# A change to a kernel

A Trainium2 kernel in raw Bass. Each change is traced through the code before it is run; then its result is given, and at the end why.

## The inputs

From the reference program:

~~~python
kernel_name = 'mk_prb_d1_jaxref_r8_d7edf2'
_drawn_inputs = setup_inputs
def setup_inputs(seed: int=0):
    np.random.seed(seed)
    _w = jnp.asarray
    def _L0_attn_setup():
        import jax, jax.numpy as jnp
        import numpy as np
        B, S, E, H = (2, 256, 256, 16)
        D = E // H
        NEG = -1e+30
        def alibi_slopes(n_heads):
            return jnp.asarray(2.0 ** (-8.0 * np.arange(1, n_heads + 1) / n_heads), dtype=jnp.float32)
        key = jax.random.key(seed)
        ks = jax.random.split(key, 5)
        sc = 0.02
        return {'x': jax.random.normal(ks[0], (B, S, E), dtype=jnp.float32), 'Wq': jax.random.normal(ks[1], (E, E), dtype=jnp.float32) * sc, 'Wk': jax.random.normal(ks[2], (E, E), dtype=jnp.float32) * sc, 'Wv': jax.random.normal(ks[3], (E, E), dtype=jnp.float32) * sc, 'Wo': jax.random.normal(ks[4], (E, E), dtype=jnp.float32) * sc, 'bo': jnp.zeros((E,), dtype=jnp.float32)}
    _L0_attn_in = _L0_attn_setup()
    def _L0_ffn_setup():
        import jax, jax.numpy as jnp
        import numpy as np
        TOP_K = 2
        key = jax.random.key(seed)
        ks = jax.random.split(key, 4)
        G, S, F, E, H = (4, 256, 256, 8, 256)
        return {'x': jax.random.normal(ks[0], (G, S, F), dtype=jnp.float32), 'router_logits': jax.random.normal(ks[1], (F, E), dtype=jnp.float32) * 0.02, 'gating_einsum': jax.random.normal(ks[2], (E, 2, H, F), dtype=jnp.float32) * 0.02, 'linear': jax.random.normal(ks[3], (E, H, F), dtype=jnp.float32) * 0.02, 'per_expert_scale': jnp.ones((E,), dtype=jnp.float32), 'router_scale': jnp.ones((F,), dtype=jnp.float32)}
    _L0_ffn_in = _L0_ffn_setup()
    _d = {'L0_attn_x': _L0_attn_in['x'], 'L0_attn_Wq': _L0_attn_in['Wq'], 'L0_attn_Wk': _L0_attn_in['Wk'], 'L0_attn_Wv': _L0_attn_in['Wv'], 'L0_attn_Wo': _L0_attn_in['Wo'], 'L0_attn_bo': _L0_attn_in['bo'], 'L0_ffn_router_logits': _L0_ffn_in['router_logits'], 'L0_ffn_gating_einsum': _L0_ffn_in['gating_einsum'], 'L0_ffn_linear': _L0_ffn_in['linear'], 'L0_ffn_per_expert_scale': _L0_ffn_in['per_expert_scale'], 'L0_ffn_router_scale': _L0_ffn_in['router_scale']}
    _x0 = _d['L0_attn_x']
    _d['L0_attn_x'] = jax.random.normal(jax.random.fold_in(jax.random.key(seed), 1), (4, 1024, 256), dtype=_x0.dtype)
    del _x0
    return _d
def setup_inputs(seed=0):
    import zlib
    import numpy as np
    out = dict(_drawn_inputs(seed))
    spreads = {'L0_attn_bo': (0.0, 0.1),
     'L0_ffn_per_expert_scale': (1.0, 0.6),
     'L0_ffn_router_scale': (1.0, 0.6)}
    factors = {'L0_attn_Wq': 8.0,
     'L0_attn_Wk': 8.0,
     'L0_attn_Wv': 3.573,
     'L0_attn_Wo': 3.581,
     'L0_ffn_router_logits': 5.078,
     'L0_ffn_gating_einsum': 4.379,
     'L0_ffn_linear': 4.382}
    for name, (base, spread) in spreads.items():
        noise = np.random.default_rng([zlib.crc32(name.encode()), seed]).standard_normal(out[name].shape)
        drawn = base * np.exp(spread * noise) if base else spread * noise
        out[name] = jnp.asarray(drawn.astype(out[name].dtype))
    for name, factor in factors.items():
        out[name] = (out[name] * factor).astype(out[name].dtype)
    return out
~~~

## The kernel

This version passes the check below. Parts that the changes do not touch are left out, as marked.

~~~python
from contextlib import ExitStack
import concourse.bass as bass
from concourse import mybir
import math
import numpy as np
P = 128
F32 = mybir.dt.float32
BF16 = mybir.dt.bfloat16
I32 = mybir.dt.int32
U32 = mybir.dt.uint32
U16 = mybir.dt.uint16
ALU = mybir.AluOpType
# ... lines 13 to 24 left out
XR = 4
NST = (2 * TOK + NE * (P - 1)) // P
LN_EPS, RMS_EPS = 1e-5, 1e-6
# ... lines 28 to 49 left out
DIAG = [[c for c, kt, q0, _ in u if q0 == kt * P] for u in UNITS]
MASKED = [sum(map(len, DIAG[:u])) for u in range(NU + 1)]
def pv_pieces(u):
# ... lines 53 to 55 left out
    diagonal = [(c, kt, q0, P) for c, kt, q0, _ in unit if q0 == kt * P]
# ... lines 57 to 67 left out
PV_AT = [[] for _ in range(PAIRS)]
# ... lines 69 to 88 left out
SOFTMAX_AT = (1, 5)
MAP_FROM = 5
MAP_UNITS = (6, 7, 8, 9)
def item_orders():
    seq = [(0, k) for k in range(NI - 1)] + [(1, 0), (1, 1), (0, NI - 1)] + [(1, k) for k in range(2, LEAD)]
    for t in range(B * NQ):
        for p, pair in enumerate(PAIR_ITEMS):
            seq += [COUNTS] * ((t, p) == COUNT_AT) + [(t + j, k) for j, k in pair if t + j < B * NQ]
    return {item: n for n, item in enumerate(item for item in seq if item[1] != NI - 1)}
ITEM_NO = item_orders()
EARLY = {(3, place): (0, k) for k, place in enumerate((3, 4, 6))}
EARLY |= {(4 + i, place): (0, 3 + 5 * i + k) for i in range(3) for k, place in enumerate((1, 2, 3, 4, 6))}
EARLY |= {(7, 1 + k): (1, k) for k in range(LEAD)}
N_EARLY = NI - 1 + LEAD
ROWS_AT = {(2, q): (0, (2 * q, 2 * q + 1)) for q in range(3)} | {(4 + k, 1): (1, (2 * k, 2 * k + 1)) for k in range(3)}
assert [ITEM_NO[item] for _, item in sorted(EARLY.items())] == list(range(N_EARLY))
ALONE = ITEM_NO[EARLY[7, 5]]
def max_slot(n):
    return 0 if n < ALONE else (n - ALONE + 1) % 2
def score_slots():
    p, = [p for p, pair in enumerate(PAIR_ITEMS) if (1, NI - 1) in pair]
    seq = [("T", 0)] + [("S", 0, h) for h in range(4)]
    for n in range(1, B * NQ * NU):
        t, j = (n - 1) // NU, (n - 1) % NU + 1
        for h in range(4):
            seq.append(("S", n, h))
            if p // 2 + 1 == j and 2 * (p % 2) == h and t + 1 < B * NQ:
                seq.append(("T", t + 1))
    return seq, {user: i for i, user in enumerate(seq)}
SCORE_SEQ, SCORE_AT = score_slots()
def score_buffers():
    spread = SCORE_AT["S", NU * (B * NQ - 1) + 1, 0]
    buffer, was, last = {}, {}, {}
    for i, user in enumerate(SCORE_SEQ):
        k = i - spread
        if i == 0:
            buffer[user], was[user] = SRING + 2, None
            continue
        buffer[user] = (i - 1) % SRING if k < 0 else SRING + k % 7 if k % 7 < 4 else (spread - 1 + k % 7 - 4) % SRING
        was[user] = last.get(buffer[user])
        last[buffer[user]] = user
    return buffer, was
SCORE_BUF, SCORE_WAS = score_buffers()
T_UNIT, T_HEAD = next((n, h) for (_, n, h), after in zip(SCORE_SEQ[1:], SCORE_SEQ[2:]) if after == ("T", 1))
def head_buffers(nc, ctx, stacks):
    sem = lambda name: ctx.enter_context(nc.semaphore(name))
    return {
        "qs": [stacks[0:ROWS, i, 0] for i in range(NQ)],
        "ks": [stacks[0:ROWS, i, 1] for i in range(NQ)],
        "stack_in": [sem(f"stack_in{i}") for i in range(NQ)],
        "const_in": sem("const_in"),
    }
STACK_DMAS = 2 * len(Q_PART)
def load_rows(sp, scratch, heads, b, hq, products):
    parts_of = scratch["qk"][hq]
    for r in products:
        for side, dst, part in ((0, heads["qs"][hq], Q_PART[r]), (1, heads["ks"][hq], K_PART[r])):
            src = parts_of[part, 4 * HD * side:4 * HD * (side + 1), S * b:S * (b + 1)]
            sp.dma_start(dst[r:R_ALIBI:len(Q_PART), :, :], src.rearrange("(h d) t -> d h t", d=HD)).then_inc(heads["stack_in"][hq], 16)
def load_quad(sp, scratch, heads, b, hq):
    load_rows(sp, scratch, heads, b, hq, range(len(Q_PART)))
class Room:
    def __init__(self, buffer):
        self.words, self.at = buffer, 0
    def __call__(self, shape, dt=F32):
        n = math.prod(shape[1:]) // (2 if dt is BF16 else 1)
        part = self.words[0:shape[0], self.at:self.at + n]
        self.at += n
        if dt is not F32:
            part = part.bitcast(dt)
        dims = "abcde"[:len(shape) - 1]
        return part.rearrange(f"p ({' '.join(dims)}) -> p {' '.join(dims)}", **dict(zip(dims, shape[1:])))
def project(nc, ctx, ins, scratch, keep, heads, ahead):
    sem = lambda name: ctx.enter_context(nc.semaphore(name))
    ident, mhalf, vals = keep["ident"], keep["mhalf"], keep["vals"]
    sums = lambda first, end: Room(keep["ctxT"][:, first:end].rearrange("p t s -> p (t s)"))
    in_probs = Room(keep["probs"][:, :, :, :].rearrange("p a h c -> p (a h c)"))
    parts = sums(0, 3)([P, NQ, 3, CH], BF16)
    small = sums(3, 4)
    w_vr = small([P, DH, D + NE])
# ... lines 169 to 175 stand in the diff
    xT = in_probs([P, 2, DH, CH])
    xn = in_probs([P, 2, 4, D])
    x_in = keep["x_in"]
    tpsum = keep["mpsum"][:, 1].rearrange("p (h c) -> p h c", h=DH)
    qkpsum = keep["spsum"]
    vpsum = [keep["spsum"][:, 2], keep["cpsum"]]
    weights_in = sem("weights_in")
    unused_set = sem("unused_set")
    mask_set = sem("mask_set")
    const_set = sem("const_set")
    rweight_set = sem("rweight_set")
# ... lines 187 to 192 stand in the diff
    dve_step = sem("dve_step")
    pool_step = sem("pool_step")
    mv_ready = sem("mv_ready")
    rstd_ready = sem("rstd_ready")
    rms_ready = sem("rms_norm_ready")
    xn_ready = sem("xn_ready")
    tp_ready = sem("tp_ready")
    xT0_ready = sem("xT0_ready")
    xT1_ready = sem("xT1_ready")
    qk_ready = sem("qk_ready")
    p1_ready = sem("p1_ready")
    rest_ready = sem("rest_ready")
    p2_ready = sem("p2_ready")
    p3_ready = sem("p3_ready")
# ... lines 207 to 222 stand in the diff
        sp.dma_start(w_vr[:, :, D:D + NE], ins["w_r"]).then_inc(weights_in, 16)
        sp.dma_start(rscale[:, :], ins["router_scale"]).then_inc(weights_in, 16)
        sp.dma_start(w_qk[:, :, :, :], ins["w_qk"]).then_inc(weights_in, 16)
        for i in range(1, XR):
            sp.dma_start(x_in[:, i], x_rows[i]).then_inc(x_loaded[i], 16)
        def stores(c, par, load):
            sp.wait_ge(xn_ready, c + 1)
            sp.dma_start(xn_rows[ds(c, 1)].rearrange("a p t d -> (a p) t d"), xn[:, par]).then_inc(x_stored[par], 16)
            if load:
                sp.dma_start(x_in[:, c % XR], x_rows[c + XR]).then_inc(x_loaded[c % XR], 16)
            for q in range(NQ):
                sp.wait_ge(p3_ready, 4 * c + q + 1 + RING)
                sp.dma_start(scratch["qk"][q].rearrange("a p t -> p a t")[:, :, ds(CH * c, CH)],
                             parts[:, q]).then_inc(parts_stored[q], 16)
                if (c, q) == (NC - 1, 1):
                    ahead["maxima_rows"](sp, 0, 0)
                if (c, q) == (2, 0):
                    for j in range(NQ):
                        sp.wait_ge(parts_stored[j], 16 + 16 * 2)
                if (c, q) in ROWS_AT:
                    load_rows(sp, scratch, heads, 0, *ROWS_AT[c, q])
        sp.wait_ge(unused_set, 2)
        sp.dma_start(scratch["map"].rearrange("(p s) c -> p (s c)", p=P), unused[:, :, :].rearrange("p s c -> p (s c)")).then_inc(map_stored, 16)
        sp.dma_start(keep["escale"][:, :], ins["expert_scale"].partition_broadcast(P)).then_inc(map_stored, 16)
        for q in range(NQ):
            sp.dma_start(heads["qs"][q][R_ALIBI:R_MAX, :, :], ins["c_q"][q]).then_inc(heads["const_in"], 16)
            sp.dma_start(heads["ks"][q][R_ALIBI:ROWS, :, :], ins["c_k"]).then_inc(heads["const_in"], 16)
        for c in range(NC):
            stores(c, c % 2, c + XR < NC)
    def on_gpsimd(pool):
        pool.sem_inc(p3_ready, RING)
        pool.memset(ident[:, :], 0.0).then_inc(pool_step, 1)
        pool.memset(mhalf[:, :], -0.5).then_inc(const_set, 1)
        pool.wait_ge(pool_step, 1)
        pool.affine_select(out=ident[:, :], in_=ident[:, :], compare_op=ALU.not_equal, fill=1.0,
                           base=0, pattern=[[-1, P]], channel_multiplier=1).then_inc(const_set, 1)
# ... lines 259 to 272 stand in the diff
            pool.tensor_tensor(msq[:, par], rsq[:, par], mv[:, par, :, 1], ALU.mult).then_inc(pool_step, 1)
            pool.wait_ge(pool_step, k + 3)
            pool.tensor_scalar(msqe[:, par], msq[:, par], RMS_EPS, None, ALU.add).then_inc(pool_step, 1)
            pool.wait_ge(pool_step, k + 4)
            pool.tensor_tensor(rms[:, par], msqe[:, par], mhalf[:, 0:4], ALU.pow).then_inc(pool_step, 1)
            pool.wait_ge(pool_step, k + 5)
            if c >= 2:
                pool.wait_ge(v_taken, 4 * (c - 1) + RING)
            pool.tensor_scalar(rscaled[:, par], rms[:, par], float(D) ** -0.5, None, ALU.mult).then_inc(rms_ready, 1)
        pool.iota(unused[:, :, 0], pattern=[[0, NST]], base=0, channel_multiplier=1).then_inc(unused_set, 1)
        pool.iota(unused[:, :, 1], pattern=[[1, NST]], base=2 * TOK, channel_multiplier=NST).then_inc(unused_set, 1)
        for c in range(2):
            rstds(c, c)
        def body(c, par, nxt, i):
            if not nxt:
                ahead["split_maxima"](pool, 0)
            for q in range(NQ):
                pool.wait_ge(p2_ready, 4 * c + q + 1)
                pool.tensor_tensor(parts[:, q, 2], rest[:, q % 2], parts[:, q, 1], ALU.subtract).then_inc(p3_ready, 1)
            if c + 2 < NC:
                rstds(c + 2, par)
        mask = keep["mask"]
        pool.memset(mask[:, :], 0.0).then_inc(mask_set, 1)
        pool.wait_ge(mask_set, 1)
        pool.affine_select(out=mask[:, :], in_=mask[:, :], compare_op=ALU.is_ge, fill=NEG,
                           base=S - P, pattern=[[-1, S]], channel_multiplier=1).then_inc(mask_set, 1)
        early = keep["route"]
        pool.iota(early["rank_of"], pattern=[[-1, NE]], base=NE, channel_multiplier=0, allow_small_or_imprecise_dtypes=True).then_inc(mask_set, 1)
        pool.iota(early["tile_no"], pattern=[[1, NST], [0, NE]], base=0, channel_multiplier=0, allow_small_or_imprecise_dtypes=True).then_inc(mask_set, 1)
        pool.memset(early["reset"], 1.0).then_inc(mask_set, 1)
        pool.memset(early["ones"], 1.0).then_inc(mask_set, 1)
        pool.wait_ge(mask_set, 6)
        pool.memset(early["reset"][:, :, 0:1], 0.0).then_inc(mask_set, 1)
        pool.affine_select(out=early["tri"], in_=early["ones"], compare_op=ALU.is_gt, fill=0.0,
                           base=0, pattern=[[1, P]], channel_multiplier=-1).then_inc(mask_set, 1)
        for k in range(2):
            for c in range(2):
                pool.iota(keep["entries"][:, k, :, c], pattern=[[P, NT]], base=k * c * TOK, channel_multiplier=1).then_inc(mask_set, 1)
        chunks(pool, body)
        pool.wait_ge(mask_set, 12)
    def on_vector(dve):
        dve.sem_inc(rest_ready, RING)
        dve.sem_inc(ahead["m_taken"], ahead["RING"])
        def scale_router():
            dve.wait_ge(weights_in, 64)
            for dh in range(DH):
                last = dve.tensor_scalar(w_vr[:, dh, D:D + NE], w_vr[:, dh, D:D + NE], rscale[:, dh:dh + 1], None, ALU.mult)
            last.then_inc(rweight_set, 1)
        def early(c, place):
            if (c, place) in EARLY:
                t, k = EARLY[c, place]
                if ITEM_NO[t, k] == 0:
                    dve.wait_ge(mask_set, 12)
                ahead["max_item"](dve, t, t, k)
# ... lines 327 to 334 stand in the diff
            dve.sem_inc(passed, 1)
            for t in range(4):
                last = dve.bn_aggr(mv[:, par, t], stats[:, par, t])
            last.then_inc(mv_ready, 1)
        def normalise(c, par, i):
            dve.wait_ge(mv_ready, c + 1)
            dve.wait_ge(rstd_ready, c + 1)
            dve.wait_ge(x_stored[par], 16 * (i + 1))
            for t in range(4):
                last = dve.tensor_scalar(xn[:, par, t], x_in[:, c % XR, t], mv[:, par, t, 0:1],
                                         rstd[:, par, t:t + 1], ALU.subtract, ALU.mult)
            last.then_inc(xn_ready, 1)
        statistics(0, 0)
        normalise(0, 0, 0)
        scale_router()
        statistics(1, 1)
        def body(c, par, nxt, i):
            if nxt:
                normalise(c + 1, 1 - par, i + par)
            for q in range(NQ):
                n = 4 * c + q
                early(c, 1 + q)
                dve.wait_ge(p1_ready, n + 1)
                dve.wait_ge(p3_ready, n + 1)
                dve.tensor_tensor(rest[:, q % 2], qkpsum[:, q % 2], parts[:, q, 0], ALU.subtract).then_inc(rest_ready, 1)
            if c + 2 < NC:
                statistics(c + 2, par)
            for place in range(5, 9):
                early(c, place)
        chunks(dve, body)
    def on_scalar(act):
        act.sem_inc(v_taken, RING)
        def evacuate(c, par, dh):
            act.wait_ge(tp_ready, 2 * c + 1 + dh)
            act.activation(xT[:, par, dh], tpsum[:, dh], ACT.Copy).then_inc((xT0_ready, xT1_ready)[dh], 1)
        def first_part(c, q):
            act.wait_ge(qk_ready, 4 * c + q + 1)
            act.wait_ge(parts_stored[q], 16 * (c + 1))
            act.activation(parts[:, q, 0], qkpsum[:, q % 2], ACT.Copy).then_inc(p1_ready, 1)
        def second_part(c, q):
            act.wait_ge(rest_ready, 4 * c + q + 1 + RING)
            act.activation(parts[:, q, 1], rest[:, q % 2], ACT.Copy).then_inc(p2_ready, 1)
        for dh in range(DH):
            evacuate(0, 0, dh)
        act.wait_ge(ones_set, B)
        def body(c, par, nxt, i):
            first_part(c, 0)
            for q in range(1, NQ):
                first_part(c, q)
                second_part(c, q - 1)
                if (c, q) == (NC - 1, 2):
                    ahead["turned"](act, 0)
            if nxt:
                for dh in range(DH):
                    evacuate(c + 1, 1 - par, dh)
            act.wait_ge(rms_ready, c + 1)
            for t in range(4):
                act.wait_ge(v_ready, 4 * c + t + 1)
                act.activation(vals[c // 2][:, 4 * par + t].rearrange("p q h w -> p (q h) w")[:, :, 0:HD],
                               vpsum[t % 2][:, 0:D].rearrange("p (g w) -> p g w", w=HD), ACT.Copy)
                act.activation(keep["logits"][:, 4 * c + t, :],
                               vpsum[t % 2][:, D:D + NE], ACT.Copy, scale=rscaled[:, par, t:t + 1]).then_inc(v_taken, 1)
                if t == 0:
                    second_part(c, NQ - 1)
        chunks(act, body)
    def on_tensor(pe):
        pe.wait_ge(const_set, 2)
        def transposes(c, par):
            pe.wait_ge(xn_ready, c + 1)
            for dh in range(DH):
# ... lines 405 to 410 stand in the diff
        def early(c, place):
            if (c, place) in EARLY:
                t, k = EARLY[c, place]
                if ITEM_NO[t, k] == 0:
                    pe.wait_ge(heads["const_in"], 16 * 2 * NQ)
                ahead["products"](pe, t, 0, t, k)
        def body(c, par, nxt, i):
            early(c, 0)
            pe.wait_ge(xT0_ready, c + 1)
            pe.wait_ge(xT1_ready, c + 1)
            for q in range(NQ):
                pe.wait_ge(rest_ready, 4 * c + q + 1)
                for dh in range(DH):
                    last = pe.matmul(qkpsum[:, q % 2], w_qk[:, dh, q], xT[:, par, dh], start=dh == 0, stop=dh == DH - 1)
                last.then_inc(qk_ready, 1)
                early(c, 1 + q)
                if (c, q) == (NC - 1, 1):
                    ahead["products"](pe, 0, 0, 0, NI - 1)
            if nxt:
                transposes(c + 1, 1 - par)
            for t in range(4):
                pe.wait_ge(v_taken, 4 * c + t + 1)
                for dh in range(DH):
                    last = pe.matmul(vpsum[t % 2][:, 0:D + NE], xT[:, par, dh, t * P:(t + 1) * P], w_vr[:, dh],
                                     start=dh == 0, stop=dh == DH - 1)
                last.then_inc(v_ready, 1)
                if nxt and t == 0:
                    early(c, 6)
                elif not nxt:
                    if t >= 2:
                        ahead["first_scores"](pe, t - 2)
                    early(c, 5 + t)
        chunks(pe, body)
    stored = {"x": x_stored, "parts": parts_stored, "map": map_stored, "p3": p3_ready, "vt": v_taken, "rest": rest_ready, "iotas": mask_set}
    return {"sync": on_sync, "gpsimd": on_gpsimd, "scalar": on_scalar, "vector": on_vector, "tensor": on_tensor}, stored
def gather_rows(pool, scratch, keep, s):
    pool.indirect_dma_start(keep["rows"][:, s % RR], None, scratch["xn"],
                            bass.IndirectOffsetOnAxis(ap=keep["places"][:, s, 0:1].bitcast(U32), axis=0)).then_inc(keep["rows_in"][s % RR], 16)
def attend(nc, ctx, ins, scratch, keep, heads, stored):
    sb = lambda name, shape, dt=F32: ctx.enter_context(nc.sbuf_tensor(name, shape, dt))
    sem = lambda name: ctx.enter_context(nc.semaphore(name))
    qs, ks, vals, probs = heads["qs"], heads["ks"], keep["vals"], keep["probs"]
    junk = sb("junk", [P, 2, S], BF16)
    maxima = sb("maxima", [P, 2, 4, KT])
    mrest = sb("mrest", [P, 4 * KT])
    msplit = sb("msplit", [P, 3, 4 * KT], BF16)
    mparts = sb("mparts", [12 * KT, 2, P], BF16)
    ident_b = sb("ident_b", [P, P], BF16)
    room, early = keep["w_gu_room"], keep["route"]
    rank_of, tile_no, reset, ones, tri = (early[name] for name in ("rank_of", "tile_no", "reset", "ones", "tri"))
    logit, escale = keep["logits"][:, :, :], keep["escale"]
    hit, key, masked_l, expd, prob, picked = (room([P, NT, NE]) for _ in range(6))
    chosen = [room([P, NT, NE]) for _ in range(2)]
    cnt, run, pos = (room([P, NE, NT]) for _ in range(3))
    both = room([P, NT, NE], BF16)
    counts = [room([P, NT * NE]) for _ in range(2)]
    past = room([1, NST, NE])
    first, esum, renorm, guard, sk, slot_f = (room([P, NT]) for _ in range(6))
    top, pk = ([room([P, NT]) for _ in range(2)] for _ in range(2))
    slot_i = room([P, 3, NT], I32)
    total, tiles, ends, base = (room([P, NE]) for _ in range(4))
    total_i, tiles_i = (room([P, NE], I32) for _ in range(2))
    tile_f = room([1, NST])
    mpsum, spsum, cpsum = keep["mpsum"], keep["spsum"], keep["cpsum"]
    stack_in = heads["stack_in"]
    mrow_in = [sem(f"mrow_in{i}") for i in range(NQ)]
    cleared = sem("cleared")
    passed = sem("passed3")
    m_ready = sem("m_ready")
    m_taken = sem("m_taken")
    t_ready = sem("t_ready")
    t_taken = sem("t_taken")
    max_step = sem("max_step")
    max_split = sem("max_split")
    ident_set = sem("ident_set")
    s_ready = sem("s_ready")
    exp_done = sem("exp_done")
    masked = sem("masked")
    pv_done = sem("pv_done")
    low_done = sem("low_done")
# ... lines 491 to 512 left out
    def split_maxima(pool, t):
        top = maxima[:, t % 2].rearrange("p h q -> p (h q)")
        wait_apart(pool, m_taken, ITEM_NO[t, NI - 2] + 1 + RING)
        if t == 0:
            pool.tensor_scalar(ident_b[:, :], keep["ident"][:, :], 1.0, None, ALU.mult).then_inc(ident_set, 1)
# ... lines 518 to 521 left out
        pool.tensor_tensor(mrest[:, :], top, msplit[:, 0], ALU.add).then_inc(max_step, 1)
# ... lines 523 to 525 left out
        pool.tensor_tensor(mrest[:, :], mrest[:, :], msplit[:, 1], ALU.add).then_inc(max_step, 1)
        pool.wait_ge(max_step, 4 * t + 4)
        pool.tensor_scalar(msplit[:, 2], mrest[:, :], -1.0, None, ALU.mult).then_inc(max_split, 1)
    def max_item(dve, t, hq, k):
# ... lines 530 to 535 left out
        for h, qt, c in ITEMS[k]:
            w = (qt + 1) * P
            last = dve.tensor_tensor_reduce(junk[:, n % RING, c:c + w], mpsum[:, slot, c:c + w], keep["mask"][:, S - w:S], 1.0, 3 * NEG,
                                            ALU.add, ALU.max, maxima[:, hq % 2, h, qt:qt + 1])
# ... lines 540 to 543 left out
    def score_buffer(pe, *user):
# ... lines 545 to 547 left out
        elif was is None and SCORE_BUF[user] >= SRING:
            pe.wait_ge(m_taken, max(ITEM_NO.values()) + 1 + RING)
        elif was and was[0] == "T":
            pe.wait_ge(t_taken, was[1] + 1)
        elif was:
# ... lines 553 to 656 left out
    def on_vector(dve):
        dve.wait_ge(stored["map"], 32)
        def routing():
# ... lines 660 to 670 left out
            for k in range(2):
# ... lines 672 to 686 left out
                if k == 0:
                    settled()
                    then(dve.scalar_tensor_tensor(flat(masked_l), flat(chosen[0]), NEG, flat(logit), ALU.mult, ALU.add))
# ... lines 690 to 695 left out
            dve.tensor_tensor(both, chosen[0], chosen[1], ALU.add).then_inc(both_ready, 1)
# ... lines 697 to 699 left out
            then(dve.tensor_reduce(esum[:, :], expd, AX_X, ALU.add))
# ... lines 701 to 707 left out
            for k in range(2):
# ... lines 709 to 712 left out
                then(dve.tensor_reduce(pk[k][:, :], picked, AX_X, ALU.add))
                yield
            settled()
            then(dve.tensor_tensor(renorm[:, :], pk[0][:, :], pk[1][:, :], ALU.add))
# ... lines 717 to 720 left out
            then(dve.tensor_tensor(renorm[:, :], renorm[:, :], guard[:, :], ALU.add))
# ... lines 722 to 726 left out
            for k in range(2):
# ... lines 728 to 731 left out
                then(dve.tensor_reduce(sk[:, :], picked, AX_X, ALU.add))
# ... lines 733 to 743 left out
            then(dve.tensor_tensor_scan(flat(run), flat(reset), flat(cnt), 0.0, ALU.mult, ALU.add))
            yield
            settled()
            then(dve.tensor_scalar(total[:, :], run[:, :, NT - 1], float(P - 1), None, ALU.add))
# ... lines 748 to 756 left out
            then(dve.tensor_tensor_scan(ends[:, :], reset[:, 0, 1:NE + 1], tiles[:, :], 0.0, ALU.mult, ALU.add))
# ... lines 758 to 767 left out
            then(dve.tensor_tensor(pos, pos, in_token_order(counts[0]), ALU.add))
            yield
            settled()
            then(dve.tensor_tensor(pos, pos, base[:, :].rearrange("p (e a) -> p e a", a=1).to_broadcast([P, NE, NT]), ALU.add))
            yield
            for k in range(2):
# ... lines 774 to 777 left out
                then(dve.tensor_reduce(slot_f[:, :], picked, AX_X, ALU.add))
# ... lines 779 to 787 left out
                then(dve.scalar_tensor_tensor(keep["slot"][:, k], slot_i[:, 2], float(NST), slot_i[:, 1], ALU.mult, ALU.add))
# ... lines 789 to 793 left out
            then(dve.tensor_reduce(tile_f[:, :], past, AX_X, ALU.add))
# ... lines 795 to 915 left out
def experts(nc, ctx, ins, scratch, keep, last_weights, attention):
    sem = lambda name: ctx.enter_context(nc.semaphore(name))
# ... lines 918 to 932 left out
    def on_sync(sp):
# ... lines 934 to 937 left out
        x_rows = ins["x"].rearrange("(g p) d -> p g d", p=P)
        for g in range(0, NT, KT):
            sp.dma_start(last_weights["x"][:, g:g + KT], x_rows[:, g:g + KT, :]).then_inc(last_weights["x_in"], 16)
# ... lines 941 to 961 left out
    def rows_T(pe, s):
        pe.wait_ge(rows_in[s % RR], 16 * (s // RR + 1))
        for dh in range(DH):
            last = pe.transpose(tp[:, s % 2, dh * P:(dh + 1) * P], rows[:, s % RR, dh * P:(dh + 1) * P], keep["ident"][:, :])
# ... lines 966 to 1034 left out
def combine(nc, ctx, ins, scratch, keep, last_weights, before, out):
    done_w = Room(keep["w_gu"][:, :, :].rearrange("p e h -> p (e h)"))
    done_stacks = Room(keep["stacks"][:, 0:2].rearrange("p i s h t -> p (i s h t)").bitcast(F32))
    sem = lambda name: ctx.enter_context(nc.semaphore(name))
# ... lines 1039 to 1044 left out
    xr, x_in = last_weights["x"], last_weights["x_in"]
# ... lines 1046 to 1085 left out
    def on_gpsimd(pool):
        pool.wait_ge(w_in, 32)
        pool.wait_ge(x_in, 16 * (NT // KT))
        pool.wait_ge(before["yp_ready"], NST)
        def with_bias(n):
            if n >= 2:
                pool.wait_ge(acc_ready, n - 1)
            pool.tensor_tensor(xb[:, n % 2], xr[:, 2 * n:2 * n + 2, :], bias[:, :].rearrange("p (a d) -> p a d", a=1).to_broadcast([P, 2, D]), ALU.add).then_inc(xb_ready, 1)
        def both_rows(n):
# ... lines 1095 to 1097 left out
            pool.tensor_tensor(flat(y01[:, n % 2]), flat(yw[:, n % 2, 0]), flat(yw[:, n % 2, 1]), ALU.add).then_inc(y01_ready, 1)
# ... lines 1099 to 1103 left out
    def on_tensor(pe):
        pe.wait_ge(w_in, 32)
        pe.wait_ge(before["ctx_taken"], 1 + 2 * B * NQ)
        def turn(n):
# ... lines 1108 to 1110 left out
            for t in range(2):
                for q in range(NQ):
                    last = pe.transpose(sumsT[:, t, P * q:P * (q + 1)], keep["ctxT"][:, NQ * b + q, P * (2 * p + t):P * (2 * p + t + 1)], keep["ident"][:, :])
            last.then_inc(sumsT_ready, 1)
        def turn_back(n):
            pe.wait_ge(norm_ready, n + 1)
            for t in range(2):
                for dh in range(DH):
                    last = pe.transpose(backT[:, n % 2, D * t + P * dh:D * t + P * (dh + 1)],
                                        ctxn[:, t].rearrange("p h w -> p (h w)")[:, P * dh:P * (dh + 1)], keep["ident"][:, :])
# ... lines 1121 to 1159 left out
    def on_vector(dve):
# ... lines 1161 to 1173 left out
        def total_up(n):
# ... lines 1175 to 1178 left out
            dve.tensor_tensor(flat(acc[:, n % AR]), proj[:, n % 2], flat(xb[:, n % 2]), ALU.add).then_inc(acc_ready, 1)
        def with_rows(n):
# ... lines 1181 to 1184 left out
            dve.tensor_tensor(flat(done[:, n % 2]), flat(y01[:, n % 2]), flat(acc[:, n % AR]), ALU.add).then_inc(pair_done, 1)
# ... lines 1186 to 1197 left out
def build(nc, ins, out):
    with ExitStack() as ctx:
        sb = lambda name, shape, dt=F32: ctx.enter_context(nc.sbuf_tensor(name, shape, dt))
        keep = {
            "ident": sb("ident", [P, P]),
            "mhalf": sb("mhalf", [P, NT]),
# ... lines 1204 to 1238 left out
        keep["x_in"] = Room(keep["w_gu"][:, NE * DH // 2:].rearrange("p e h -> p (e h)"))([P, XR, 4, D])
# ... lines 1240 to 1244 left out
        last_weights = {"w_o": second_probs([P, DH, D]), "bias": second_probs([P, D]), "x": words(keep["stacks"][:, 2:4]).rearrange("p (t d) -> p t d", d=D),
                        "in": ctx.enter_context(nc.semaphore("wo_in")), "x_in": ctx.enter_context(nc.semaphore("x_rows_in"))}
# ... lines 1247 to 1255 left out
        def _(sp):
# ... lines 1257 to 1261 left out
        def _(pool):
# ... lines 1263 to 1267 left out
        def _(act):
# ... lines 1269 to 1273 left out
        def _(dve):
# ... lines 1275 to 1279 left out
        def _(pe):
# ... lines 1281 to 1287 left out
def constants():
    slopes = (2.0 ** (-8.0 * np.arange(1, NH + 1) / NH)).astype(np.float32)
    parts, rest = [], slopes.copy()
    for _ in range(3):
# ... lines 1292 to 1335 left out
~~~

## The check

Each version is built for the chip and then run in the instruction-level simulator with its race detector on. The run must end, and the outputs must be finite and agree with the reference within bounds. A version can fail by a data race, a semaphore race, a deadlock, NaN or inf, wrong values, a read of memory that it has not written, or a refusal by the build. The simulator fills memory that was never written with NaN and refuses most reads of bytes that still belong to an earlier tile.

## Change 1, to the kernel above

~~~diff
--- before.py
+++ after.py
@@ -169,7 +169,7 @@
     rscale = small([P, DH])
     stats = small([P, 2, 4, 6])
     mv = small([P, 2, 4, 2])
-    veps, rstd, rsq, msq, msqe, rms, rscaled = (small([P, 2, 4]) for _ in range(7))
+    rstd, rsq, msq, msqe, rms, rscaled = (small([P, 2, 4]) for _ in range(6))
     unused = small([P, NST, 2], I32)
     w_qk = sums(7, 8)([P, DH, NQ, P])
     rest = sums(11, 12)([P, 2, CH])
@@ -187,6 +187,7 @@
     ones_set = sem("ones_set")
     passed = sem("passed1")
     x_loaded = [sem(f"x_loaded{i}") for i in range(XR)]
+    first_in = [sem(f"first_in{t}") for t in range(4)]
     x_stored = [sem(f"x_stored{i}") for i in range(2)]
     parts_stored = [sem(f"parts_stored{i}") for i in range(NQ)]
     map_stored = sem("map_stored")
@@ -207,16 +208,17 @@
     v_ready = sem("v_ready")
     v_taken = sem("v_taken")
     RING = 2
+    WARM = 36
     def chunks(eng, body):
         for c in range(NC):
             body(c, c % 2, c + 1 < NC, c // 2)
     x_rows = ins["x"].rearrange("(c t p) d -> c p t d", c=NC, p=P)
     xn_rows = scratch["xn"].rearrange("(c t p) d -> c p t d", c=NC, p=P)
     def on_sync(sp):
+        for t in range(4):
+            sp.dma_start(x_in[:, 0, t], x_rows[0][:, t]).then_inc(first_in[t], 16)
         for i in range(2):
             sp.sem_inc(x_stored[i], 16)
-            if i == 0:
-                sp.dma_start(x_in[:, i], x_rows[i]).then_inc(x_loaded[i], 16)
         for q in range(NQ):
             sp.sem_inc(parts_stored[q], 16)
         sp.dma_start(w_vr[:, :, 0:D], ins["w_v"]).then_inc(weights_in, 16)
@@ -259,14 +261,12 @@
         for v in vals:
             pool.memset(v.rearrange("p t q h w -> p (t q h) w")[:, :, HD:VW], 1.0).then_inc(ones_set, 1)
         pool.wait_ge(const_set, 2)
-        STEPS = 5
+        STEPS = 4
         def rstds(c, par):
-            k = 1 + STEPS * c
+            k = STEPS * c
             pool.wait_ge(mv_ready, c + 1)
             pool.sem_inc(passed, 1)
-            pool.tensor_scalar(veps[:, par], mv[:, par, :, 1], LN_EPS, None, ALU.add).then_inc(pool_step, 1)
-            pool.wait_ge(pool_step, k + 1)
-            pool.tensor_tensor(rstd[:, par], veps[:, par], mhalf[:, 0:4], ALU.pow).then_inc(rstd_ready, 1)
+            pool.tensor_scalar(rstd[:, par], mv[:, par, :, 1], LN_EPS, -0.5, ALU.add, ALU.pow).then_inc(rstd_ready, 1)
             pool.wait_ge(rstd_ready, c + 1)
             pool.tensor_tensor(rsq[:, par], rstd[:, par], rstd[:, par], ALU.mult).then_inc(pool_step, 1)
             pool.wait_ge(pool_step, k + 2)
@@ -327,8 +327,13 @@
         def statistics(c, par):
             if c >= 2:
                 dve.wait_ge(rms_ready, c - 1)
-            dve.wait_ge(x_loaded[c % XR], 16 * (c // XR + 1))
+            if c % XR:
+                dve.wait_ge(x_loaded[c % XR], 16 * (c // XR + 1))
+            elif c:
+                dve.wait_ge(x_loaded[0], 16 * (c // XR))
             for t in range(4):
+                if c == 0:
+                    dve.wait_ge(first_in[t], 16)
                 last = dve.bn_stats(stats[:, par, t], x_in[:, c % XR, t])
             last.then_inc(dve_step, 1)
             dve.wait_ge(dve_step, c + 1)
@@ -405,6 +410,8 @@
                 for t in range(4):
                     last = pe.transpose(tpsum[:, dh, t * P:(t + 1) * P], xn[:, par, t, dh * P:(dh + 1) * P], ident[:, :])
                 last.then_inc(tp_ready, 1)
+        for i in range(WARM):
+            pe.transpose(qkpsum[:, 0, 0:P], ident[:, :], ident[:, :])
         transposes(0, 0)
         pe.wait_ge(weights_in, 64)
         pe.wait_ge(rweight_set, 1)
~~~

### Trace

1. The hunks, in order:
   - `small` room: `veps` is dropped, six `[P, 2, 4]` pieces remain, and `unused` and the pieces after `mv` move down.
   - Four semaphores `first_in[0..3]` are added.
   - The constant `WARM = 36` is added.
   - `on_sync`: the chunk 0 load becomes four DMAs into `x_in[:, 0, t]`, each on its own `first_in[t]`. The old load on `x_loaded[0]` is gone.
   - `rstds`: `STEPS` goes 5 to 4, `k` goes `1 + STEPS * c` to `STEPS * c`, and one two-op `tensor_scalar` replaces add plus pow.
   - `statistics`: the waits on `x_loaded` are recast and the `first_in` waits added.
   - `on_tensor`: 36 transposes of `ident` into `qkpsum[:, 0, 0:P]`, ahead of `transposes(0, 0)`.

2. Room. Each removed piece is 2*4 = 8 words per partition, 32 bytes, so the room shrinks. `Room.__call__` hands out offsets in sequence, so the remaining pieces stay disjoint. All are 4-byte types, so alignment holds. `veps` appears in the printed code only in the two removed lines of `rstds`. No stale name remains there.

3. `pool_step` arithmetic. Does every wait in `rstds` still name the right instruction? The ident memset gives 1. Increments per chunk are now rsq, msq, msqe and rms: four.
   - c=0, k=0: rsq makes 2, and the wait is k+2 = 2. msq makes 3, wait 3. msqe makes 4, wait 4. rms makes 5, wait k+5 = 5.
   - c=1, k=4: entry value 5. rsq makes 6 = k+2, msq 7, msqe 8, rms 9 = k+5.
   - c=4, k=16: entry 17, rsq 18 = k+2, rms 21 = k+5.
   - c=7, k=28: entry 29, rms 33 = k+5.

   The earlier `pool.wait_ge(pool_step, 1)` for the ident memset is met by that memset alone, since the next increment is behind it in Pool's program. No wait is short by one and none is unreachable.

4. The fused op. It computes (var + LN_EPS) to the power -0.5, in the order `ALU.add, ALU.pow`, which matches the former pair of instructions. The operand order is that of `normalise`: out, in, scalar, scalar, op0, op1. Input `mv[:, par, :, 1]` and output `rstd[:, par]` are SBUF, so the Trainium skill's rule that GpSimd cannot access PSUM is not touched. Pool already runs `pow` as a `tensor_tensor` here and `add` as a `tensor_scalar`. The Trainium skill does not say whether `pow` with an immediate in second place is legal on Pool, so a small doubt about the build stays open.

5. Hazards around `rstd`. The read of `mv` follows `pool.wait_ge(mv_ready, c + 1)`. The read by rsq follows `pool.wait_ge(rstd_ready, c + 1)`, met by the fused op. Could the write for chunk c+2 strike `rstd[:, par]` while `normalise(c)` reads it? The fused op of c+2 waits for `mv_ready` c+3, raised by `statistics(c + 2, par)`. In the DVE program, `normalise(c)` lies in body c-1, or in the prologue for c=0, and `statistics(c + 2)` at the end of body c, with DVE a strict FIFO. Pool's own read of the old value by rsq was completed by the wait on k+2. In the other direction, DVE overwrites `mv` for c+2 only after `rms_ready` c+1, and Pool reaches that increment after waiting on rstd and on all later steps. Both directions are ordered.

6. Chunk 0 load. `x_rows[0]` is (p, t, d), so `x_rows[0][:, t]` is `[128, 256]`, the shape of `x_in[:, 0, t]`. The four destinations are disjoint. Each semaphore has exactly one DMA of 16 and one wait of 16, so completions cannot fill in for one another. In `statistics(0, 0)` the wait for `first_in[t]` stands before the `bn_stats` of block t. By t=3 DVE has waited on all four, which also covers `normalise(0, 0, 0)`.

7. `x_loaded` counts. The row arrangement gives 512 rows per chunk over 4096 rows, so NC = 8, with XR = 4.
   - c=1, 2, 3: loads from `range(1, XR)`, wait 16.
   - c=4: `stores(0)` issues the load into `x_in[:, 0]`, the first on `x_loaded[0]`, raising it to 16. The wait is 16 * (4 // 4) = 16. The old formula would ask for 32; the `elif c` branch corrects it.
   - c=5, 6, 7: second load of slots 1 to 3, wait 32.

   No slot 0 wait lies beyond that, as c=8 does not exist. The deadlock suspicion closes on `dve.wait_ge(x_loaded[0], 16 * (c // XR))`.

8. Overwriting slot 0. The load of chunk 4 follows `sp.wait_ge(xn_ready, c + 1)` with c=0. That increment is on the last `normalise(0)` instruction, itself behind all four `first_in` waits and all reads of the slot. So it is ordered after the four writes too, as well as after the reads.

9. The move of `sp.sem_inc(x_stored[i], 16)` behind four DMA issues. DMA issue on SP does not wait for completion, so the credits still arrive. `normalise(0)` waits `x_stored[0]` for 16, and the DMAs ahead wait for nothing. No cycle arises.

10. Warm transposes, input side. `pe.wait_ge(const_set, 2)` opens `on_tensor`. Only the `mhalf` memset and the `affine_select` on `ident` raise `const_set`, so 2 means both have finished. `ident` is fully written before the read, by the memset and then the select. The two operands are the same 128 by 128 fp32 tile, as legal as in `transposes`.

11. Warm transposes, output side. They write 128 fp32 columns, 512 bytes, in the first bank of `spsum`. Who else touches that bank then? `first_part(0, 0)` on ACT waits for `qk_ready` 1, and DVE's `rest` read waits for `p1_ready` 1. `qk_ready` is raised only by the projection matmul later in PE order, and the Trainium skill states that matmuls start and complete in program order. ACT's `evacuate` reads `tpsum` in `mpsum`, not in `spsum`, and `vpsum[0]` is `spsum[:, 2]`. So neither ACT nor DVE is in this bank during the warm-up.

12. Do leftovers of the warm-up reach the projection? A PE fp32 transpose sets has_written bits on those columns. The first projection matmul there has `start=dh == 0` true, which clears bank bits and overwrites all 512 columns; dh=1 then adds. No reader sees the identity values. The 36 writes onto one region come from one engine and one full row tile, so the row-tile collision does not apply. They raise no semaphore, so `tp_ready` counts (1 and 2 for chunk 0) are unmoved.

13. Weighing. Counts close exactly, the removed `x_loaded` wait of chunk 0 has its replacement, and each new DMA has its own semaphore. The riskiest new access is the warm-up write into the shared `qkpsum` bank, closed by `act.wait_ge(qk_ready, 4 * c + q + 1)` together with `start=dh == 0`. What remains is the unconfirmed legality of the immediate `pow` on Pool and the total of semaphores, which the left-out lines hide. The forecast is that the version passes.

Verdict before the run: it passes the check (chance of passing: 90 in 100).

### Result

The version was refused by the build.

~~~text
AssertionError: tensor_scalar on nc.gpsimd: op0=add and op1=pow must each be one of bypass, add, subtract, mult, max, min, is_equal, is_gt, is_ge, is_le, is_lt, the Pool engine's TENSOR_SCALAR op set (neuron-cc: NCC_IXCG966 "Instruction engine check failed (Pool)"; a bit-vector op pair is a Vector-engine-only form there, NCC_IBIR766). not_equal and the bit-vector ops run on nc.vector.tensor_scalar; divide, pow, mod and abs_max on neither engine's tensor_scalar
  line 1268, in build: @block.gpsimd
  line 1270, in _: projection["gpsimd"](pool)
  line 285, in on_gpsimd: rstds(c, c)
  line 269, in rstds: pool.tensor_scalar(rstd[:, par], mv[:, par, :, 1], LN_EPS, -0.5, ALU.add, ALU.pow).then_inc(rstd_ready, 1)
~~~

## Trying a fix

The build refuses `tensor_scalar on nc.gpsimd` because `op1=pow` is outside Pool's op set for that instruction; `op0=add` is inside it. The traceback reaches line 269, the fused `rstd` line, from the first `rstds(c, c)` at line 285, so no event order is involved. Change 1 set this off by folding the addition of `LN_EPS` and the power into one `tensor_scalar`. The message rules out `pow` in Vector's `tensor_scalar` as well. The repair supplies the power through the form that the passing kernel builds, `tensor_tensor` with `mhalf`. That needs a home for the sum, `veps`, and its own `pool_step` increment and wait, hence five steps per chunk and `k = 1 + STEPS * c`. Other printed Pool `tensor_scalar` calls use only `add` or `mult`. The split load and warm-up stay.

~~~diff
--- before.py
+++ after.py
@@ -170,5 +170,5 @@
     stats = small([P, 2, 4, 6])
     mv = small([P, 2, 4, 2])
-    rstd, rsq, msq, msqe, rms, rscaled = (small([P, 2, 4]) for _ in range(6))
+    veps, rstd, rsq, msq, msqe, rms, rscaled = (small([P, 2, 4]) for _ in range(7))
     unused = small([P, NST, 2], I32)
     w_qk = sums(7, 8)([P, DH, NQ, P])
@@ -262,10 +262,12 @@
             pool.memset(v.rearrange("p t q h w -> p (t q h) w")[:, :, HD:VW], 1.0).then_inc(ones_set, 1)
         pool.wait_ge(const_set, 2)
-        STEPS = 4
+        STEPS = 5
         def rstds(c, par):
-            k = STEPS * c
+            k = 1 + STEPS * c
             pool.wait_ge(mv_ready, c + 1)
             pool.sem_inc(passed, 1)
-            pool.tensor_scalar(rstd[:, par], mv[:, par, :, 1], LN_EPS, -0.5, ALU.add, ALU.pow).then_inc(rstd_ready, 1)
+            pool.tensor_scalar(veps[:, par], mv[:, par, :, 1], LN_EPS, None, ALU.add).then_inc(pool_step, 1)
+            pool.wait_ge(pool_step, k + 1)
+            pool.tensor_tensor(rstd[:, par], veps[:, par], mhalf[:, 0:4], ALU.pow).then_inc(rstd_ready, 1)
             pool.wait_ge(rstd_ready, c + 1)
             pool.tensor_tensor(rsq[:, par], rstd[:, par], rstd[:, par], ALU.mult).then_inc(pool_step, 1)
~~~

No Pool `tensor_scalar` then carries `pow`. For chunk 0, `k` is 1 and the five increments give 2 to 6, matching waits `k + 1` to `k + 5`; each later chunk adds five to both. The `small` room returns to its passing size. The refusal came before the Vector and Tensor programs were built, so the `first_in` waits, the warm transposes or the four added semaphores could still hide a fault, but their printed ordering closes and a pass is likely. Chance of passing: 91 in 100.

The patched version passed the check.

The pass confirms that the addition in `tensor_scalar` followed by the power in `tensor_tensor` is accepted and that the split load, the `first_in` waits and the 36 warm transposes hold in the simulator; the patched version was not run on a chip. The patch cures the fault. It gives up the fused op and the room saving. `rsq[:, par]` could have held the sum instead of `veps`, since it is rewritten only after `rstd_ready`; no run tried that.

## Why change 1 failed

The deciding rule comes from the build's message: the build checks both op slots of a Pool `tensor_scalar` against a fixed set, whatever the operands hold. Before the change these lines were protected by their form: `tensor_scalar` did only the addition of `LN_EPS`, and the power was a `tensor_tensor` against `mhalf`, as it still is for `rms`.

On a chip. The build refuses this version, so no program exists and nothing reaches a chip.

The trace in hindsight. Step 4 met the right line and did not follow it through. It set beside it that Pool "already runs `pow` as a `tensor_tensor` here and `add` as a `tensor_scalar`" and noted a "small doubt", and step 13 then forecast a pass. Legality in one instruction form was allowed to soften the question for another.

The printed code held a warning. Both printed `ALU.pow` uses of the passing kernel, for `rstd` and `rms`, were `tensor_tensor` against `mhalf`, a buffer memset to -0.5. The exponent was kept as a tensor although a scalar slot was at hand, and each root cost a separate add and wait. That pattern is likely a detour around a missing op; it does not prove it.

Step 2 is slightly off: `veps` also stood in the removed room line, not only in the two lines of `rstds`. The `pool_step` counts of step 3 recount correctly for `STEPS = 4`, but no run tested them, since the patched version went back to five steps. The `x_loaded` counts of step 7 stand in the patched version, which passed.

To carry over. When a change puts an ALU op into either op slot of a `tensor_scalar`, check that op against the set for that instruction and engine. Here `pow` is accepted in Pool's `tensor_tensor`, and by the message it is refused in the `tensor_scalar` of Pool and of Vector alike.
